# A change to a kernel

A Trainium2 kernel in raw Bass. Each change is traced through the code before it is run; then its result is given, and at the end why.

## The inputs

From the reference program:

~~~python
kernel_name = 'mk_gnn_resnorm_d2_gnn_r8_9c9253'
~~~

The reference program's inputs, by name, type and shape:

~~~text
x: float32 [2500, 256]
src: int32 [82500]
dst: int32 [82500]
edge_attr_3: float32 [82500, 3]
edge_attr_64: float32 [82500, 64]
edge_attr_8: float32 [82500, 8]
edge_weight: float32 [82500]
L0_gnn_fc_w1: float32 [8, 64]
L0_gnn_fc_w2: float32 [64, 320]
L0_gnn_lin_w0: float32 [64, 64]
L0_gnn_lin_w1: float32 [64, 64]
L1_gnn_Wq: float32 [256, 256]
L1_gnn_bq: float32 [256]
L1_gnn_Wk: float32 [256, 256]
L1_gnn_bk: float32 [256]
L1_gnn_Wv: float32 [256, 256]
L1_gnn_bv: float32 [256]
L1_gnn_We: float32 [64, 32]
L1_gnn_be: float32 [32]
L1_gnn_Wo: float32 [256, 256]
L1_gnn_bo: float32 [256]
L1_gnn_ln1_g: float32 [256]
L1_gnn_ln1_b: float32 [256]
L1_gnn_ln2_g: float32 [256]
L1_gnn_ln2_b: float32 [256]
L1_gnn_W1: float32 [256, 1024]
L1_gnn_b1: float32 [1024]
L1_gnn_W2: float32 [1024, 256]
L1_gnn_b2: float32 [256]
L1_gnn_alpha: float32 [1]
L1_gnn_beta: float32 [1]
~~~

## The kernel

This version passes the check below. Parts that the changes do not touch are left out, as marked.

~~~python
from contextlib import ExitStack
import numpy as np
import concourse.bass as bass
from concourse import mybir
F32 = mybir.dt.float32
BF16 = mybir.dt.bfloat16
I32 = mybir.dt.int32
ALU = mybir.AluOpType
ACT = mybir.ActivationFunctionType
AX = mybir.AxisListType
P = 128
NODES = 2500
EDGES = 82500
MUL = 64
D = 4 * MUL
HEADS = 8
DH = D // HEADS
ED = 64
NB = 8
NH = 64
NPATH = 5
FF = 4 * D
FT = FF // 128
# ... lines 24 to 26 left out
CHUNKS = 4
SUPER = CHUNKS * P
BLOCKS = P // HEADS
COLS = -(-(-(-EDGES // P)) // BLOCKS) * BLOCKS
SUPERS = COLS // CHUNKS
EDGES_PAD = COLS * P
NODES_PAD = WINDOWS * P
HALVES = 2 * WINDOWS
SPAN = 64
IDLE = HALVES
TURN = 4
TABLE = -(-(SUPERS * WINDOWS + 2 * TURN) // 512) * 512
MAX_TURNS = TABLE // TURN - 2
FAR = 4096.0
NEG = -1.0e30
FIRST = -3.0e38
TINY = 1.0e-30
SLOTS = 8
RING = 4
BANKS = 2
PARTNERS = 16
GROUP = PARTNERS * P
GROUPS = EDGES_PAD // GROUP
ROW = DH + 2
HEAD = DH + 1
KV = D + HEADS * HEAD
STEP_TABLE = 512 * 21
MAX_STEPS = (EDGES + SLOTS - 1) // SLOTS + WINDOWS
LAPPED = 15
NOBODY = WINDOWS + 1
SORT_CHUNKS = -(-EDGES // P)
BINS = P
class Held:
    pass
def step_of(nc, eng, code_row, i):
    code = eng.value_load(code_row[0:1, bass.ds(i, 1)], min_val=0, max_val=(SUPERS - 1) * SPAN + IDLE)
    sc = nc.s_assert_within(eng.snap(code // SPAN), 0, SUPERS - 1,
                            skip_runtime_bounds_check_because="a step's code holds a super-chunk's number")
# ... lines 65 to 74 stand in the diff
            return ctx.enter_context(nc.sbuf_tensor(name, shape, dt))
        dst_i = sb("dst_i", [P, COLS], I32)
        win_i = sb("win_i", [P, COLS], I32)
        win_f = sb("win_f", [P, COLS])
        pad_far = sb("pad_far", [P, COLS])
        vec = sb("vec", [P, COLS, 3])
        vec2 = sb("vec2", [P, COLS, 3])
        length = sb("length", [P, COLS])
        inv_len = sb("inv_len", [P, COLS])
        win_hi = sb("win_hi", [P, SUPERS])
        win_lo = sb("win_lo", [P, SUPERS])
        hi = sb("hi", [P, 2])
        lo = sb("lo", [P, 2])
        count = sb("count", [P, 2])
        count_i = sb("count_i", [P, 2], I32)
        count0 = sb("count0", [P, 2])
        has = sb("has", [P, 2])
        first = sb("first", [P, 2])
        after = sb("after", [P, 2])
        code_of = sb("code_of", [P, 2])
        iota_step = sb("iota_step", [P, TABLE])
        from_first = sb("from_first", [P, 2, 512])
        member = sb("member", [P, 2, 512])
        code_t = sb("code_t", [1, 512])
        total = sb("total", [1, 2])
        total1 = sb("total1", [1, 1])
        total_i = sb("total_i", [1, 1], I32)
        along = sb("along", [P, COLS + 1], I32)
        falls = sb("falls", [P, COLS])
        fall = sb("fall", [P, 1])
        chunks_f = sb("chunks_f", [1, 1])
        step_blocks = sb("step_blocks", [1, 1], I32)
        blocks_f = sb("blocks_f", [1, 1])
        ps_t = ctx.enter_context(nc.psum_tensor("ps_t", [P, 2, 512], F32))
        ps_n = ctx.enter_context(nc.psum_tensor("ps_n", [P, 512], F32))
        ps_c = ctx.enter_context(nc.psum_tensor("ps_c", [1, 2, 512], F32))
# ... lines 111 to 121 left out
        t_pe = ctx.enter_context(nc.semaphore("t_pe"))
# ... lines 123 to 130 left out
        def _(sp):
# ... lines 132 to 137 left out
            for half in range(2):
# ... lines 139 to 141 left out
                for path, place in enumerate((0, 4, 2, 1, 3)):
                    sp.dma_start(g.w2[half * NH:(half + 1) * NH, half, place * MUL:(place + 1) * MUL],
                                 g.fc_w2[:, path * MUL:(path + 1) * MUL]).then_inc(t_w, 16)
            sp.wait_ge(t_x, 32)
        @block.gpsimd
        def _(pool):
# ... lines 148 to 151 left out
            pool.iota(g.iota_node[:], [[1, (WINDOWS + 1) * P]], base=0, channel_multiplier=0,
# ... lines 153 to 177 left out
        def _(pe):
# ... lines 179 to 187 left out
            pe.matmul(ps_n[:, 8:9], g.ones[:], fall[:], start=True, stop=True, skip_group_check=True)
            pe.matmul(ps_n[0:1, 4:6], g.ones[:, 0:1], count[:], start=True, stop=True,
                      skip_group_check=True).then_inc(t_pe, 1)
            pe.wait_ge(t_blocks, 1)
            blocks = pe.value_load(step_blocks[0:1, 0:1], min_val=1, max_val=TABLE // 512)
            with pe.Fori(0, blocks) as b:
                pe.wait_ge(t_mem, b + 1)
                for row, lhs in ((0, code_of), (1, g.ones)):
                    for c in range(2):
                        mm = pe.matmul(ps_c[:, row, :], lhs[:, c:c + 1], member[:, c, :],
                                       start=(c == 0), stop=(c == 1))
                mm.then_inc(t_made, 1)
        @block.vector
        def _(dve):
            done = [0]
            def then(ins):
                done[0] += 1
                ins.then_inc(t_dve, 1)
# ... lines 206 to 211 left out
            dve.tensor_reduce(win_hi[:], win_f[:].rearrange("p (s c) -> p s c", c=CHUNKS), AX.X,
                              ALU.max).then_inc(t_turn, 1)
            dve.tensor_reduce(win_lo[:], pad_far[:].rearrange("p (s c) -> p s c", c=CHUNKS), AX.X,
# ... lines 215 to 218 left out
            dve.tensor_copy(g.rec[:, :, 0], dst_i[:])
# ... lines 220 to 254 left out
            then(dve.tensor_scalar(total1[:], total1[:], float(TURN - 1), None, ALU.add))
            then(dve.tensor_copy(total_i[:], total1[:]))
            then(dve.tensor_scalar(g.turns[:], total_i[:], TURN.bit_length() - 1, None, ALU.arith_shift_right))
# ... lines 258 to 263 left out
            with dve.Fori(0, blocks) as b:
                steps = iota_step[:, bass.ds(b * 512, 512)]
                for c in range(2):
                    dve.tensor_scalar(from_first[:, c, :], steps, first[:, c:c + 1], None, ALU.is_ge).then_inc(t_from, 1)
                    dve.wait_ge(t_from, b * 2 + c + 1)
                    ins = dve.scalar_tensor_tensor(member[:, c, :], steps, after[:, c:c + 1], from_first[:, c, :],
                                                   ALU.is_lt, ALU.mult)
                ins.then_inc(t_mem, 1)
                dve.wait_ge(t_made, b + 1)
                dve.scalar_tensor_tensor(code_t[:], ps_c[:, 1, :], 2.0, iota_step[0:1, bass.ds(b * 512, 512)], ALU.mult,
                                         ALU.mult).then_inc(t_code, 1)
                dve.wait_ge(t_code, b * 3 + 1)
                dve.scalar_tensor_tensor(code_t[:], ps_c[:, 0, :], float(IDLE), code_t[:], ALU.add,
                                         ALU.add).then_inc(t_code, 1)
                dve.wait_ge(t_code, b * 3 + 2)
                dve.tensor_copy(g.code[:, bass.ds(b * 512, 512)], code_t[:]).then_inc(t_code, 1)
                dve.wait_ge(t_code, b * 3 + 3)
            dve.wait_ge(t_act, 1)
            then(dve.tensor_scalar(length[:], length[:], 1e-9, None, ALU.add))
            then(dve.reciprocal(inv_len[:], length[:]))
            for j in range(3):
                dve.scalar_tensor_tensor(g.rec[:, :, 1 + j], vec[:, :, j], float(np.sqrt(3.0)), inv_len[:],
                                         ALU.mult, ALU.mult)
            dve.wait_ge(t_w, 16 * 2 * (2 + NPATH))
            dve.tensor_scalar(g.w1[:], g.w1[:], 1.0 / float(np.sqrt(NB)), None, ALU.mult)
            out = 1.0 / (np.sqrt(NH) * AVG_NEIGH * np.sqrt(MUL))
            r2, r3 = 1.0 / np.sqrt(2.0), 1.0 / np.sqrt(3.0)
            for path, scale in enumerate((r2, r3 * r2, r3, r3 * r2, r3)):
                cols = g.w2[:, :, path * MUL:(path + 1) * MUL]
                dve.tensor_scalar(cols, cols, float(out * scale), None, ALU.mult)
def stage_messages(nc, g):
    with ExitStack() as ctx:
        def sb(name, shape, dt=F32):
            return ctx.enter_context(nc.sbuf_tensor(name, shape, dt))
        emb = sb("emb", [P, 2, SUPER // 2])
        hid = sb("hid", [2 * NH, 2, SUPER // 2])
        idx = sb("idx", [P, TURN, CHUNKS], I32)
        feat = sb("feat", [P, TURN, CHUNKS, 2, 4, MUL])
# ... lines 302 to 307 stand in the diff
        ps_a = ctx.enter_context(nc.psum_tensor("ps_a", [P, 2, 512], F32))
        m_zero = ctx.enter_context(nc.semaphore("m_zero"))
        m_emb = [ctx.enter_context(nc.semaphore(f"m_emb{u}")) for u in range(2)]
        m_snd = [g.lasting.enter_context(nc.semaphore(f"m_snd{u}")) for u in range(TURN)]
        m_hps = ctx.enter_context(nc.semaphore("m_hps"))
        m_hid = ctx.enter_context(nc.semaphore("m_hid"))
        m_w = ctx.enter_context(nc.semaphore("m_w"))
        m_idx = ctx.enter_context(nc.semaphore("m_idx"))
# ... lines 316 to 328 stand in the diff
            turns = sp.value_load(g.turns[0:1, 0:1], min_val=0, max_val=MAX_TURNS)
            sp.wait_ge(m_zero, 1)
            def load(i, u):
                sc, _w = step_of(nc, sp, g.code, i)
                sp.wait_ge(m_hps, i + 1)
                at = (u % 2) * NH
                sp.dma_start(emb[at:at + 2 * NB, u // 2 % 2, :],
                             g.emb_t[:, bass.ds(sc * (SUPER // 2), SUPER // 2)]).then_inc(m_emb[u % 2], 16)
            load(0, 0)
            load(1, 1)
            with sp.Fori(0, turns) as t:
                for u in range(TURN):
                    load(t * TURN + u + 2, u + 2)
        @block.gpsimd
        def _(pool):
            turns = pool.value_load(g.turns[0:1, 0:1], min_val=0, max_val=MAX_TURNS)
            def senders(i, u):
                sc, _w = step_of(nc, pool, g.code, i)
                pool.wait_ge(m_prod, i + 1)
                pool.tensor_copy(idx[:, u, :], g.src_i[:, bass.ds(sc * CHUNKS, CHUNKS)]).then_inc(m_idx, 1)
            def gather(i, u):
                pool.wait_ge(m_idx, i + 1)
                pool.sem_inc(g.asked, 1)
                for c in range(CHUNKS):
                    pool.indirect_dma_start(
                        out=feat[:, u, c, 0, :, :].rearrange("p a b -> p (a b)"), out_offset=None, in_=g.x_rows,
                        in_offset=bass.IndirectOffsetOnAxis(ap=idx[:, u, c:c + 1], axis=0),
# ... lines 356 to 367 stand in the diff
            act.dma_start(g.rows[EDGES_PAD:, :].rearrange("(p e) r -> p (e r)", p=P),
                          bass.AP(g.ef_t.tensor, 0, [[COLS * ROW, P], [1, COLS * ROW]])).then_inc(m_spare, 16)
            def prepare(i, u, landed):
                sc, _w = step_of(nc, act, g.code, i)
                act.activation(rec_a[:, u % 2, :, :], g.rec[:, bass.ds(sc * CHUNKS, CHUNKS), :],
                               ACT.Copy).then_inc(m_reca, 1)
                act.wait_ge(m_hps, i + 3)
                act.activation(hid[:, u % 2, :], ps_h[:, u % 2, 0:SUPER // 2], ACT.Silu).then_inc(m_hid, 1)
                act.wait_ge(m_reca, i + 1)
                act.wait_ge(m_snd[u % TURN], landed)
                act.wait_ge(m_prod, i + 1)
                for c in range(CHUNKS):
                    for j in range(3):
                        ins = act.activation(vsh[:, u % TURN, c, j, :, :], feat[:, u % TURN, c, 0, :, :], ACT.Copy,
                                             scale=rec_a[:, u % 2, c, 1 + j:2 + j])
                ins.then_inc(m_vsh, 1)
            prepare(0, 0, 16 * CHUNKS)
            with act.Fori(0, turns) as t:
                for u in range(1, TURN + 1):
                    prepare(t * TURN + u, u, (t + 1 + u // TURN) * (16 * CHUNKS))
            act.wait_ge(m_spare, 16)
        @block.tensor
        def _(pe):
            turns = pe.value_load(g.turns[0:1, 0:1], min_val=0, max_val=MAX_TURNS)
            def hidden_pair(u, landed):
                pe.wait_ge(m_emb[0], landed)
                pe.wait_ge(m_emb[1], landed)
                for step in range(2):
                    rows = slice(step * NH, (step + 1) * NH)
                    pe.matmul(ps_h[:, step, 0:SUPER // 2], g.w1[rows, :], emb[rows, u // 2 % 2, :], start=True, stop=True,
                              skip_group_check=True).then_inc(m_hps, 1)
            def weights(i, u):
                pe.wait_ge(m_hid, i + 1)
                for c in (0, 2, 1, 3):
                    half, at = c // 2, (c % 2) * P
                    rows = slice(half * NH, (half + 1) * NH)
                    mm = pe.matmul(ps_w[:, c, 0:NPATH * MUL], hid[rows, u % 2, at:at + P], g.w2[rows, half, :],
                                   start=True, stop=True, skip_group_check=True)
                    mm.then_inc(m_w, 1)
            hidden_pair(0, 16)
            weights(0, 0)
            pe.wait_ge(m_clear, 2)
            with pe.Fori(0, turns) as t:
                for u in range(TURN):
                    i = t * TURN + u
                    pe.wait_ge(m_prod, i + 1 + TURN)
                    weights(i + 1, u + 1)
# ... lines 415 to 428 stand in the diff
            dve.sem_inc(m_prod, TURN)
            dve.sem_inc(m_used, 2)
            dve.sem_inc(m_acc, 1)
            dve.memset(emb[:], 0.0).then_inc(m_zero, 1)
            dve.memset(msg[:, :, :, 3 * D:], 1.0).then_inc(m_clear, 1)
            dve.memset(ps_a[:], 0.0).then_inc(m_clear, 1)
            dve.wait_ge(m_clear, 2)
            turns = dve.value_load(g.turns[0:1, 0:1], min_val=0, max_val=MAX_TURNS)
            def add_sums(i, u, w):
                dve.wait_ge(m_acc, i + 1)
                dve.tensor_tensor(g.sums[:, bass.ds(w + 1, 1), :], g.sums[:, bass.ds(w + 1, 1), :],
                                  ps_a[:, u % 2:u % 2 + 1, 0:D + 1], ALU.add).then_inc(m_acc, 1)
            with dve.Fori(0, turns) as t:
                for u in range(TURN):
                    i = t * TURN + u
                    sc, w = step_of(nc, dve, g.code, i)
                    if u < 2:
                        _sc, w_before = step_of(nc, dve, g.code_before, i)
                    else:
                        w_before = earlier.pop(0)
                    if u == 0:
                        earlier = []
                    earlier.append(w)
                    v, f = vsh[:, u], feat[:, u]
                    at = lambda row, part: v.offset + row * D + part * MUL
# ... lines 454 to 479 stand in the diff
                i = turns * TURN + k
                _sc, w_before = step_of(nc, dve, g.code_before, i)
                dve.wait_ge(m_used, i + 1)
                add_sums(i, k, w_before)
def stage_order(nc, g):
    with ExitStack() as ctx:
        def sb(name, shape, dt=F32):
            return ctx.enter_context(nc.sbuf_tensor(name, shape, dt))
        deg = sb("deg", [P, WINDOWS])
        beside = sb("beside", [P, WINDOWS])
        bin_of = sb("bin_of", [P, WINDOWS])
        equal = sb("equal", [P, WINDOWS, BINS], BF16)
        above = sb("above", [P, WINDOWS, BINS], BF16)
        above_f = sb("above_f", [P, BINS])
        above_n = sb("above_n", [P, BINS], BF16)
        ahead = sb("ahead", [P, WINDOWS, BINS], BF16)
        strict = sb("strict", [P, P])
        strict_b = sb("strict_b", [P, P], BF16)
        ones_b = sb("ones_b", [P, P], BF16)
        hit = sb("hit", [P, WINDOWS, BINS])
        rank_f = sb("rank_f", [P, WINDOWS])
        so_far = sb("so_far", [P, WINDOWS])
        prior = sb("prior", [P, WINDOWS])
        first = sb("first_edge", [P, WINDOWS, 4])
        pad_first = sb("pad_first", [1, 4])
        shift = sb("shift_r", [P, 1])
        src_f = sb("src_f", [P, COLS])
        lin_w = sb("lin_w", [P, 6, P])
        lin_s = sb("lin_s", [P, 6, P], I32)
        ps_r = ctx.enter_context(nc.psum_tensor("ps_rank", [P, 5, 512], F32))
        ps_l = ctx.enter_context(nc.psum_tensor("ps_lin", [P, 2, 512], F32))
        ps_p = ctx.enter_context(nc.psum_tensor("ps_first", [P, 512], F32))
        r_dve = ctx.enter_context(nc.semaphore("r_dve"))
        r_bins = ctx.enter_context(nc.semaphore("r_bins"))
        r_prior = ctx.enter_context(nc.semaphore("r_prior"))
        r_turn = ctx.enter_context(nc.semaphore("r_turn"))
# ... lines 516 to 545 left out
        def _(pe):
# ... lines 547 to 554 left out
            for k in range(5):
                four = equal[:, 4 * k:4 * k + 4, :].rearrange("p a b -> p (a b)")
                pe.matmul(ps_r[:, k, :], strict_b[:], four, start=True, stop=False, skip_group_check=True)
            pe.wait_ge(r_bins, 3)
            for k in range(5):
                pe.matmul(ps_r[:, k, :].rearrange("p (a b) -> p a b", a=4), ones_b[:],
                          above_n[:].rearrange("p (a b) -> p a b", a=1).broadcast_to([P, 4, BINS]),
                          start=False, stop=False, skip_group_check=True)
# ... lines 563 to 566 left out
            for k in range(5):
                four = ahead[:, 4 * k:4 * k + 4, :].rearrange("p a b -> p (a b)")
                mm = pe.matmul(ps_r[:, k, :], ones_b[:], four, start=False, stop=True, skip_group_check=True)
            mm.then_inc(r_rank, 1)
# ... lines 571 to 574 left out
        def _(dve):
            done = [0]
            def then(ins):
                done[0] += 1
                ins.then_inc(r_dve, 1)
                dve.wait_ge(r_dve, done[0])
            bins = g.count512[:, 0:BINS].rearrange("p (a b) -> p a b", a=1).broadcast_to([P, WINDOWS, BINS])
            mine = bin_of[:].rearrange("p (w b) -> p w b", b=1).broadcast_to([P, WINDOWS, BINS])
# ... lines 583 to 591 left out
            dve.tensor_tensor(equal[:], bins, mine, ALU.is_equal).then_inc(r_bins, 1)
# ... lines 593 to 624 left out
def stage_project(nc, g):
    SETS = GROUPS // 2 + 1
    APART = GROUPS - SETS
    with ExitStack() as ctx:
        def sb(name, shape, dt=F32):
            return ctx.enter_context(nc.sbuf_tensor(name, shape, dt))
# ... lines 631 to 656 left out
        rows = sb("rows", [P, 2, 2, PARTNERS, ROW])
        ps_a = ctx.enter_context(nc.psum_tensor("ps_a2", [P, 512], F32))
        ps_u = ctx.enter_context(nc.psum_tensor("ps_u", [P, 512], F32))
        ps_n = ctx.enter_context(nc.psum_tensor("ps_n2", [P, 512], F32))
        ps_q = ctx.enter_context(nc.psum_tensor("ps_q", [P, 512], F32))
        ps_kv = ctx.enter_context(nc.psum_tensor("ps_kv", [P, 512], F32))
        ps_e = ctx.enter_context(nc.psum_tensor("ps_e", [P, 2, 512], F32))
# ... lines 664 to 696 left out
        def _(sp):
            def edge_features(s, u):
                for n in range(2):
                    group = g.ef_t[:, bass.ds((s + n * APART) * GROUP, GROUP)].rearrange("f (j h e) -> f j h e", j=2, h=2)
# ... lines 701 to 703 left out
            def store_rows(s, u, half):
                sp.dma_start(g.rows[bass.ds((s + half * APART) * GROUP, GROUP), :].rearrange("(p c) r -> p (c r)", p=P),
                             rows[:, u, half].rearrange("p c r -> p (c r)")).then_inc(p_rst[u], 16)
            def window(w, u, last):
                sp.wait_ge(p_xn, w + 1)
                sp.dma_start(xw[:, u, :], g.x_rows[bass.ds(w * P + 2 * P, P), :]).then_inc(p_x[u], 16)
# ... lines 710 to 712 left out
                at = bass.ds(w * P, P)
                sp.wait_ge(p_rows, w + 2)
                sp.sem_inc(g.asked, 1)
# ... lines 716 to 725 left out
            sp.dma_start(be[:], g.be.rearrange("(a d) -> a d", a=1).broadcast_to([P, DH])).then_inc(p_w, 16)
            for n, w in enumerate(g.w_qkv):
                sp.dma_start(w_qkv[:, :, n * D:(n + 1) * D], w.rearrange("(k p) n -> p k n", p=P)).then_inc(p_w, 16)
            for n, b in enumerate(g.b_qkv):
                sp.dma_start(bias[:, n * D:(n + 1) * D],
                             b.rearrange("(a d) -> a d", a=1).broadcast_to([P, D])).then_inc(p_w, 16)
# ... lines 732 to 751 left out
        def _(pool):
# ... lines 753 to 758 left out
            def put_x1(w, u):
                pool.tensor_copy(to[:, u:u + 1], g.rank_i[:, bass.ds(w, 1)]).then_inc(p_to, 1)
                pool.wait_ge(p_to, w + 1)
                pool.wait_ge(p_x1, w + 1)
                pool.sem_inc(g.asked, 1)
# ... lines 764 to 766 left out
            def put_q(w, u):
                pool.wait_ge(p_q, w + 2)
                pool.sem_inc(g.asked, 1)
# ... lines 770 to 791 left out
        def _(act):
# ... lines 793 to 795 left out
            def set_out(w):
                half = P // 2
                act.wait_ge(p_turn, w + 1)
                act.activation(agg[:], g.sums[:, bass.ds(w * 2 + 1, 1), 0:D].rearrange("p a d -> p (a d)"), ACT.Copy)
                act.activation(beside[0:half, :], g.sums[0:half, bass.ds(w * 2 + 2, 1), 0:D].rearrange("p a d -> p (a d)"),
                               ACT.Copy)
                act.activation(beside[half:, :], g.sums[half:, bass.ds(w * 2, 1), 0:D].rearrange("p a d -> p (a d)"),
# ... lines 803 to 810 left out
            def edge_data(s, u):
                pair = bass.ds(s, APART + 1)
                act.activation(rows[:, u, :, :, DH], ew_g[:, pair, :][:, ::APART, :], ACT.Copy)
                act.activation(rows[:, u, :, :, DH + 1].bitcast(I32), src_g[:, pair, :][:, ::APART, :],
# ... lines 815 to 821 left out
            with act.Fori(0, WINDOWS // 2) as t:
                for u in range(2):
# ... lines 824 to 826 left out
                    for k in range(2):
                        ins = act.activation(xn_t[:, k, :], ps_n[:, k * P:(k + 1) * P], ACT.Identity,
                                             bias=shift[:, k:k + 1], scale=gain[:, k:k + 1])
                    ins.then_inc(p_xnt, 1)
# ... lines 831 to 835 left out
        def _(pe):
            pe.sem_inc(p_eva, 2)
            def turn_sums(w):
                pe.wait_ge(p_agg, w + 1)
                for k in range(2):
                    cols = slice(k * P, (k + 1) * P)
                    pe.matmul(ps_a[:, cols], agg[:, cols], g.ident[:], start=True, stop=False, skip_group_check=True)
                    mm = pe.matmul(ps_a[:, cols], beside[:, cols], g.swap[:], start=False, stop=True, skip_group_check=True)
                mm.then_inc(p_turn, 1)
            def update(w):
                pe.wait_ge(p_aggt, w + 1)
                for k in range(2):
                    mm = pe.matmul(ps_u[:, k * P:(k + 1) * P], agg_t[:, k, :], g.lin[:, k, :], start=True,
                                   stop=True, skip_group_check=True)
                mm.then_inc(p_upd, 1)
            def edge_parts(s, u, bank):
                pe.wait_ge(p_eva, s * 2 + bank + 1)
                for j in range(2):
                    half = ef[:, u, bank, j * 512:(j + 1) * 512].rearrange("f (e c) -> f c e", c=PARTNERS)
                    mm = pe.matmul(ps_e[j * 2 * DH:(j + 1) * 2 * DH, bank, :].rearrange("p (c e) -> p c e", c=PARTNERS),
                                   w_e[:], half, start=True, stop=True, skip_group_check=True)
                mm.then_inc(p_ep, 1)
# ... lines 858 to 863 left out
            with pe.Fori(0, WINDOWS // 2) as t:
                for u in range(2):
                    w = t * 2 + u
                    pe.wait_ge(p_xn, w + 1)
                    for k in range(2):
                        mm = pe.transpose(ps_n[:, k * P:(k + 1) * P], xn[:, k * P:(k + 1) * P], g.ident[:])
                    mm.then_inc(p_turn2, 1)
# ... lines 871 to 879 left out
                    for k in range(2):
                        mm = pe.matmul(ps_q[:, 0:D], xn_t[:, k, :], w_qkv[:, k, 0:D], start=(k == 0), stop=(k == 1))
                    mm.then_inc(p_qkv, 1)
                    edge_parts(w + 1, (u + 1) % 2, 1)
        @block.vector
        def _(dve):
# ... lines 886 to 895 left out
            def norms(w, u, landed):
                link = [w * NORMS]
                def then(ins):
                    link[0] = link[0] + 1
                    ins.then_inc(p_norm, 1)
# ... lines 901 to 905 left out
                for n, (of, to) in enumerate(((y[:], x1[:, u, :]), (x1[:, u, :], xn[:]))):
# ... lines 907 to 911 left out
                    ins = dve.tensor_scalar(to, of, mv[:, n, 0:1], rstd[:, n:n + 1], ALU.subtract, ALU.mult)
                    if n == 0:
                        then(ins)
                        dve.sem_inc(p_x1, 1)
                ins.then_inc(p_xn, 1)
            def edge_parts(s, u, bank):
                dve.wait_ge(p_ep, s * 2 + bank + 1)
                dve.transpose(rows[:, u, bank, :, 0:DH],
# ... lines 920 to 923 left out
            dve.tensor_tensor(keys, keys, be[:].rearrange("p (a d) -> p a d", a=1).broadcast_to([P, HEADS, DH]),
# ... lines 925 to 945 left out
def stage_ready(nc, g):
    with ExitStack() as ctx:
        def sb(name, shape, dt=F32):
            return ctx.enter_context(nc.sbuf_tensor(name, shape, dt))
# ... lines 950 to 954 left out
        after = sb("after2", [WINDOWS, 1])
        past = sb("past", [WINDOWS, 512])
        fours = sb("fours", [WINDOWS, 128])
        late = sb("late", [WINDOWS, 1])
# ... lines 959 to 990 left out
        d_after = ctx.enter_context(nc.semaphore("d_after"))
        d_blocks = ctx.enter_context(nc.semaphore("d_blocks"))
        d_past = ctx.enter_context(nc.semaphore("d_past"))
        d_win = ctx.enter_context(nc.semaphore("d_win"))
# ... lines 995 to 1007 left out
        def _(sp):
# ... lines 1009 to 1014 left out
            for tile, b, n in ((g.b_o, g.bo, D), (g.b_2, g.b2, D), (g.alpha_s, g.alpha, 1), (g.beta_s, g.beta, 1)):
                sp.dma_start(tile[:], b.rearrange("(a d) -> a d", a=1).broadcast_to([P, n])).then_inc(d_q, 16)
# ... lines 1017 to 1020 left out
            with sp.Fori(0, chunks) as i:
                sp.wait_ge(d_done, i + 1)
                sp.dma_start(dst_c[:], g.dst_row[bass.ds(i * P + 1, P)].rearrange("(p a) -> p a", a=1)).then_inc(d_chunk, 16)
                sp.dma_start(row_c[:], g.rows[bass.ds(i * P, P), :]).then_inc(d_chunk, 16)
            sp.wait_ge(d_q, 32 + 16 * 10)
        @block.gpsimd
        def _(pool):
            pool.memset(g.acc[:], 0.0)
            chunks = pool.value_load(g.sort_chunks[0:1, 0:1], min_val=1, max_val=SORT_CHUNKS)
            with pool.Fori(0, chunks) as i:
                pool.wait_ge(d_node, i + 1)
                pool.sem_inc(g.asked, 1)
# ... lines 1033 to 1036 left out
                pool.sem_inc(g.asked, 1)
                pool.indirect_dma_start(
                    out=g.rows, out_offset=bass.IndirectOffsetOnAxis(ap=pos_i[:], axis=0),
# ... lines 1040 to 1046 left out
        def _(pe):
# ... lines 1048 to 1050 left out
            pe.matmul(ps_s[0:1, 8:9], steps[:], g.ones[0:WINDOWS, 0:1], start=True, stop=True,
                      skip_group_check=True).then_inc(d_after, 1)
            pe.wait_ge(d_blocks, 1)
            blocks = pe.value_load(blocks_i[0:1, 0:1], min_val=1, max_val=STEP_TABLE // 512)
            with pe.Fori(0, blocks) as b:
                pe.wait_ge(d_past, b * 2 + 1)
                pe.sem_inc(g.asked, 1)
                pe.matmul(ps_b[:], g.ones[0:WINDOWS, 0:1], past[:], start=True, stop=True).then_inc(d_win, 1)
                pe.wait_ge(d_past, b * 2 + 2)
                pe.sem_inc(g.asked, 1)
                pe.matmul(ps_s[0:1, 128:256], g.ones[0:WINDOWS, 0:1], lap[:], start=True, stop=True,
                          skip_group_check=True).then_inc(d_win, 1)
# ... lines 1063 to 1067 left out
        def _(dve):
            done = [0]
            def then(ins):
                done[0] += 1
                ins.then_inc(d_dve, 1)
# ... lines 1073 to 1107 left out
            then(dve.tensor_scalar(late[:], g.node[0:WINDOWS, 0:1], 4.0, None, ALU.mult))
            then(dve.tensor_tensor(late[:], late[:], after[:], ALU.max))
            then(dve.tensor_scalar(late[:], late[:], 2.5, None, ALU.add))
# ... lines 1111 to 1117 left out
            with dve.Fori(0, blocks) as b:
                dve.tensor_scalar(past[:], g.count512[0:WINDOWS, :], after[:], None, ALU.is_ge).then_inc(d_past, 1)
                dve.tensor_scalar(lap[:], fours[:], late[:], None, ALU.subtract).then_inc(d_link, 1)
# ... lines 1121 to 1124 left out
                dve.tensor_scalar(late[:], late[:], 512.0, None, ALU.subtract).then_inc(d_link, 1)
# ... lines 1126 to 1128 left out
                dve.tensor_copy(g.step_window[:, bass.ds(b * 512 + 1, 512)], ps_b[:]).then_inc(d_link, 1)
                dve.wait_ge(d_win, b * 2 + 2)
                dve.tensor_scalar(g.lap_window[:, bass.ds(b * 128 + 2, 128)], ps_s[0:1, 128:256], float(NOBODY), None,
# ... lines 1132 to 1137 left out
            with dve.Fori(0, chunks) as i:
                link = [i * LINKS]
                def step(ins):
                    link[0] = link[0] + 1
                    ins.then_inc(d_sort, 1)
# ... lines 1143 to 1153 left out
                step(dve.tensor_scalar(same[:], ps_d[:, 0:P], node[:], None, ALU.is_equal))
# ... lines 1155 to 1166 left out
            dve.sem_inc(g.asked, 1)
def stage_attend(nc, g):
    with ExitStack() as ctx:
        def sb(name, shape, dt=F32):
            return ctx.enter_context(nc.sbuf_tensor(name, shape, dt))
# ... lines 1172 to 1184 left out
        ps_o = ctx.enter_context(nc.psum_tensor("ps_sum", [P, BANKS, 512], F32))
        ps_q = ctx.enter_context(nc.psum_tensor("ps_query", [P, RING, 2, D], F32))
# ... lines 1187 to 1203 left out
        ps_a = ctx.enter_context(nc.psum_tensor("ps_att", [P, 512], F32))
        ps_f = ctx.enter_context(nc.psum_tensor("ps_ff", [P, 512], F32))
        w_pe = ctx.enter_context(nc.semaphore("w_pe"))
# ... lines 1207 to 1225 left out
        v_sum = ctx.enter_context(nc.semaphore("v_sum"))
# ... lines 1227 to 1233 left out
        HALF = SLOTS // 2
        LINKS = 5
        LEAD = RING - 1
        def window_of(eng, i):
            return eng.value_load(g.step_window[0:1, bass.ds(i, 1)], min_val=0, max_val=WINDOWS)
        def done_window(eng, i):
            return eng.value_load(g.lap_window[0:1, bass.ds(i, 1)], min_val=0, max_val=NOBODY)
        @block.sync
        def _(sp):
            whole = sp.value_load(g.laps_but_one[0:1, 0:1], min_val=1, max_val=MAX_LAPS)
            with sp.Fori(0, whole) as t:
                out = done_window(sp, t + 2)
                sp.wait_ge(w_pe, t * 4 + 4)
                sp.dma_start(x1[:], g.x1_rows[bass.ds(out * P, P), :]).then_inc(w_x1, 16)
        @block.gpsimd
        def _(pool):
# ... lines 1250 to 1253 left out
            def edges(u):
                pool.indirect_dma_start(
                    out=edge_f[:, u].rearrange("p s r -> p (s r)"), out_offset=None, in_=g.rows,
# ... lines 1257 to 1296 left out
        def _(act):
# ... lines 1298 to 1300 left out
            def point(i, u, w):
                mine = g.state[:, bass.ds(w, 1), :].rearrange("p a c -> p (a c)")
# ... lines 1303 to 1310 left out
            def query(u, w):
                act.activation(ps_q[:, u, 1, :], g.q[:, bass.ds(w, 1), :].rearrange("p a d -> p (a d)"), ACT.Copy)
# ... lines 1313 to 1320 left out
            def keep(i, u):
                w = window_of(act, i)
                act.activation(g.acc[:, bass.ds(w, 1), :].rearrange("p a d -> p (a d)"), ps_o[:, u % BANKS, 0:HEADS * HEAD],
# ... lines 1324 to 1347 left out
            def gelu(f):
                at_f = f % HALF
# ... lines 1350 to 1357 left out
            def attention_out(t):
                act.wait_ge(w_pe, t * 4 + 5)
                act.activation(att_t[:].rearrange("p a b -> p (a b)"), ps_a[:, 0:D], ACT.Copy)
                for f in range(HALF):
                    ins = gelu(f)
                ins.then_inc(w_act, 1)
            def deviations(t):
                act.wait_ge(w_pe, t * 4 + 6)
                for f in range(HALF, FT):
# ... lines 1367 to 1393 left out
        def _(pe):
            whole = pe.value_load(g.laps_but_one[0:1, 0:1], min_val=1, max_val=MAX_LAPS)
            pe.sem_inc(w_pe, 4)
            def step(k, u):
# ... lines 1398 to 1400 left out
                for half in range(2):
                    pe.wait_ge(v_msg, k * 2 + half + 1)
                    for s in range(half * HALF, (half + 1) * HALF):
                        mm = pe.matmul(out, g.ident[:], kv[:, u, s, D:], start=(s == 0), stop=False,
                                       skip_group_check=True)
                    mm.then_inc(v_used, 1)
                pe.wait_ge(v_kept, k + 1)
                pe.matmul(out, g.ident[:], kept[:, u % BANKS, :], start=False, stop=True,
                          skip_group_check=True).then_inc(v_sum, 1)
            def hidden(fs):
                for f in fs:
                    at_f = f % HALF
                    for n in range(2):
                        mm = pe.matmul(ps_f[:, at_f * P:(at_f + 1) * P], g.w_1[:, n, f * P:(f + 1) * P], xn_t[:, n, :],
                                       start=(n == 0), stop=(n == 1), skip_group_check=True)
                return mm
            def turn_attention(t):
                pe.wait_ge(w_act, t * 3 + 1)
                hidden(range(HALF))
                pe.wait_ge(w_dve, t * 3 + 4)
                for n in range(2):
                    mm = pe.transpose(ps_a[:, n * P:(n + 1) * P], att[:, n * P:(n + 1) * P], g.ident[:])
                mm.then_inc(w_pe, 1)
            def project(t):
                pe.wait_ge(w_act, t * 3 + 2)
                hidden(range(HALF, FT))
                for n in range(2):
                    pe.matmul(ps_a[:, D:], att_t[:, n, :], g.w_o[:, n, :], start=(n == 0), stop=False,
                              skip_group_check=True)
                pe.matmul(ps_a[:, D:], g.ident[:], g.b_o[:], start=False, stop=False, skip_group_check=True)
                pe.wait_ge(w_x1, t * 16 + 16)
                pe.matmul(ps_a[:, D:], g.ident[:], x1[:], start=False, stop=True,
                          skip_group_check=True).then_inc(w_pe, 1)
            def output(t):
                pe.matmul(ps_f[:, 0:D], g.ident[:], g.b_2[:], start=True, stop=False, skip_group_check=True)
                pe.matmul(ps_f[:, 0:D], g.ident[:], both[:], start=False, stop=False, skip_group_check=True)
                for f in range(FT):
                    mm = pe.matmul(ps_f[:, 0:D], gel[:, f, :], g.w_2[:, f, :], start=False, stop=(f == FT - 1),
                                   skip_group_check=True)
                return mm
# ... lines 1441 to 1443 left out
            def turn_normed(t):
                pe.wait_ge(w_dve, t * 3 + 6)
                pe.matmul(ps_a[:, D:], g.ident[:], x1[:], start=False, stop=True, skip_group_check=True)
                for n in range(2):
                    mm = pe.transpose(ps_a[:, n * P:(n + 1) * P], xn[:, n * P:(n + 1) * P], g.ident[:])
                mm.then_inc(w_pe, 1)
# ... lines 1450 to 1457 left out
        def _(dve):
# ... lines 1459 to 1477 left out
            def keys(k, t, u):
                dve.wait_ge(v_kv[u], (t + 1) * (16 * SLOTS))
                rows = kv[:, u, :, 0:D].rearrange("p s (h d) -> p s h d", h=HEADS)
                part = ps_q[:, u, 0, :].rearrange("p (s a d) -> p s a d", s=SLOTS, a=1)
                dve.wait_ge(v_query, k + 1)
                dve.tensor_tensor(rows, rows, part.broadcast_to([P, SLOTS, HEADS, DH]), ALU.add).then_inc(v_own, 1)
            def scores(k, u):
                rows = kv[:, u, :, 0:D]
                s = score[:, u, 0:SLOTS, :]
                dve.wait_ge(v_own, k * 6 + 1)
                dve.tensor_tensor(rows, rows, ps_q[:, u, 1:2, :].broadcast_to([P, SLOTS, D]),
                                  ALU.mult).then_inc(v_own, 1)
                dve.wait_ge(v_own, k * 6 + 2)
                dve.tensor_reduce(s, rows.rearrange("p s (h d) -> p s h d", h=HEADS), AX.X, ALU.add).then_inc(v_own, 1)
                dve.wait_ge(v_own, k * 6 + 3)
                dve.tensor_tensor(s, s, edge_f[:, u, :, DH:DH + 1].broadcast_to([P, SLOTS, HEADS]),
# ... lines 1494 to 1496 left out
                dve.scalar_tensor_tensor(s, beyond[:, u, :].rearrange("p (s a) -> p s a", a=1).broadcast_to([P, SLOTS, HEADS]),
# ... lines 1498 to 1503 left out
                dve.tensor_tensor(every, every, top[:, u:u + 1, :].broadcast_to([P, SLOTS + 1, HEADS]),
                                  ALU.subtract).then_inc(v_arg, 1)
            def values(k, u):
                by = ps_q[:, u, 0, 0:SLOTS * HEADS].rearrange("p (s h a) -> p s h a", s=SLOTS, a=1)
                dve.wait_ge(v_exp, k + 1)
                for half in range(2):
                    slots = slice(half * HALF, (half + 1) * HALF)
                    vals = kv[:, u, slots, D:].rearrange("p s (h d) -> p s h d", h=HEADS)[:, :, :, 0:DH]
                    dve.tensor_tensor(vals, vals, by[:, slots].broadcast_to([P, HALF, HEADS, DH]),
# ... lines 1513 to 1516 left out
                dve.tensor_tensor(by_head(kept[:, u % BANKS, :]), by_head(ps_o[:, (u - 1) % BANKS, 0:HEADS * HEAD]),
                                  fade[:, u, :].rearrange("p (h d) -> p h d", d=1).broadcast_to([P, HEADS, HEAD]),
                                  ALU.mult).then_inc(v_kept, 1)
            def divide(t):
                out = done_window(dve, t + 2)
                heads = g.acc[:, bass.ds(out, 1), :].rearrange("p a (h d) -> p (a h) d", h=HEADS)
# ... lines 1523 to 1527 left out
                dve.scalar_tensor_tensor(att[:].rearrange("p (h d) -> p h d", h=HEADS),
                                         heads[:, :, 0:DH], g.has[:, bass.ds(out, 1)],
                                         den[:].rearrange("p (h d) -> p h d", d=1).broadcast_to([P, HEADS, DH]),
# ... lines 1531 to 1537 left out
            def norms(t):
# ... lines 1539 to 1545 left out
                dve.tensor_copy(to[:], g.ids[:, bass.ds(out, 1)])
# ... lines 1547 to 1566 left out
def stage_output(nc, g):
    LEFT = WINDOWS - LAPPED
    HALF = FT // 2
    with ExitStack() as ctx:
        def sb(name, shape, dt=F32):
            return ctx.enter_context(nc.sbuf_tensor(name, shape, dt))
# ... lines 1573 to 1589 left out
        ps_a = ctx.enter_context(nc.psum_tensor("ps_a6", [P, 512], F32))
        ps_o = ctx.enter_context(nc.psum_tensor("ps_o", [P, 512], F32))
        ps_n = ctx.enter_context(nc.psum_tensor("ps_n6", [P, 512], F32))
        ps_f = ctx.enter_context(nc.psum_tensor("ps_f", [P, FT, P], F32))
        ps_y = ctx.enter_context(nc.psum_tensor("ps_y", [P, 512], F32))
# ... lines 1595 to 1619 left out
        def _(pool):
            for w in range(LEFT):
                pool.wait_ge(o_res, w + 1)
                pool.sem_inc(g.asked, 1)
# ... lines 1624 to 1628 left out
        def _(act):
# ... lines 1630 to 1632 left out
            def normed_out(w):
                act.wait_ge(o_turn2, w + 1)
                for k in range(2):
                    ins = act.activation(xn_t[:, k, :], ps_n[:, k * P:(k + 1) * P], ACT.Identity,
                                         bias=g.ln2_shift[:, k:k + 1], scale=g.ln2_gain[:, k:k + 1])
                ins.then_inc(o_xnt, 1)
            def gelu(w, half):
                act.wait_ge(o_ff, w * 2 + half + 1)
                for f in range(half * HALF, (half + 1) * HALF):
                    ins = act.activation(gel[:, f, :], ps_f[:, f, :], ACT.Gelu, bias=g.b1_s[:, f:f + 1])
                ins.then_inc(o_gel, 1)
# ... lines 1644 to 1661 left out
        def _(pe):
            def turn_attention(w):
                pe.wait_ge(o_att, w + 1)
                for k in range(2):
                    mm = pe.transpose(ps_a[:, k * P:(k + 1) * P], att[:, k * P:(k + 1) * P], g.ident[:])
                mm.then_inc(o_turn, 1)
            def project(w):
                pe.wait_ge(o_attt, w + 1)
                for k in range(2):
                    mm = pe.matmul(ps_o[:, 0:D], att_t[:, k, :], g.w_o[:, k, :], start=(k == 0), stop=(k == 1))
                mm.then_inc(o_o, 1)
            def turn_normed(w):
                pe.wait_ge(o_xn, w + 1)
                for k in range(2):
                    mm = pe.transpose(ps_n[:, k * P:(k + 1) * P], xn[:, k * P:(k + 1) * P], g.ident[:])
                mm.then_inc(o_turn2, 1)
            def hidden(half):
                for f in range(half * HALF, (half + 1) * HALF):
                    for k in range(2):
                        mm = pe.matmul(ps_f[:, f, :], g.w_1[:, k, f * P:(f + 1) * P], xn_t[:, k, :],
                                       start=(k == 0), stop=(k == 1), skip_group_check=True)
                mm.then_inc(o_ff, 1)
            def output(fs):
                for f in fs:
                    mm = pe.matmul(ps_y[:, 0:D], gel[:, f, :], g.w_2[:, f, :], start=(f == 0), stop=(f == FT - 1),
                                   skip_group_check=True)
                return mm
# ... lines 1689 to 1691 left out
            for w in range(LEFT):
# ... lines 1693 to 1702 left out
                output(range(HALF))
                pe.wait_ge(o_gel, w * 2 + 2)
                output(range(HALF, FT - 2))
# ... lines 1706 to 1709 left out
        def _(dve):
# ... lines 1711 to 1720 left out
            def divide(w):
# ... lines 1722 to 1727 left out
                dve.scalar_tensor_tensor(att[:].rearrange("p (h d) -> p h d", h=HEADS),
                                         heads[:, :, 0:DH], g.has[:, LAPPED + w:LAPPED + w + 1],
                                         den[:].rearrange("p (h d) -> p h d", d=1).broadcast_to([P, HEADS, DH]),
                                         ALU.mult, ALU.mult).then_inc(o_att, 1)
            def attention(w, u):
                link = [w * FIRST]
                def then(ins):
                    link[0] = link[0] + 1
                    ins.then_inc(o_first, 1)
# ... lines 1737 to 1747 left out
            for w in range(LEFT):
                u = w % 2
                link = [w * LAST]
                def then(ins):
                    link[0] = link[0] + 1
                    ins.then_inc(o_last, 1)
# ... lines 1754 to 1765 left out
def build(nc, g):
# ... lines 1767 to 1769 left out
    g.rows = nc.dram_tensor("rows_e", (2 * EDGES_PAD, ROW), F32).ap()
# ... lines 1771 to 1774 left out
    with ExitStack() as ctx:
        g.lasting = ctx
        g.asked = ctx.enter_context(nc.semaphore("asked"))
        def sb(name, shape, dt=F32, within=ctx):
            return within.enter_context(nc.sbuf_tensor(name, shape, dt))
# ... lines 1780 to 1789 left out
        with ExitStack() as messages:
# ... lines 1791 to 1793 left out
            with ExitStack() as edges:
                g.iota_node = sb("iota_node", [P, (WINDOWS + 1) * P], within=edges)
                codes = sb("codes", [1, TABLE + 2], I32, within=edges)
                g.codes = codes
                g.code, g.code_last, g.code_before = codes[:, 2:TABLE + 2], codes[:, 1:TABLE + 1], codes[:, 0:TABLE]
# ... lines 1799 to 1801 left out
                g.rec = sb("rec", [P, COLS, 4], within=edges)
                g.w1 = sb("w1", [P, 2 * NH], within=edges)
                g.w2 = sb("w2", [2 * NH, 2, NPATH * MUL], within=edges)
# ... lines 1805 to 1842 left out
def by_half(a):
    rows = by_feature(a)
    return np.ascontiguousarray(rows.reshape(len(rows), SUPERS, 2, SUPER // 2).transpose(2, 0, 1, 3)
                                .reshape(2 * len(rows), EDGES_PAD // 2))
def kernel(**inputs):
    import concourse.bacc as bacc
    from concourse.bass_utils import run_bass_kernel_spmd
    order = np.concatenate([np.arange(MUL)] + [MUL + 3 * np.arange(MUL) + j for j in range(3)])
# ... lines 1851 to 1917 left out
~~~

## The check

Each version is built for the chip and then run in the instruction-level simulator with its race detector on. The run must end, and the outputs must be finite and agree with the reference within bounds. A version can fail by a data race, a semaphore race, a deadlock, NaN or inf, wrong values, a read of memory that it has not written, or a refusal by the build. The simulator fills memory that was never written with NaN and refuses most reads of bytes that still belong to an earlier tile.

## Change 1, to the kernel above

~~~diff
--- before.py
+++ after.py
@@ -65,10 +65,6 @@
     w = nc.s_assert_within(eng.snap(code % SPAN), 0, IDLE,
                            skip_runtime_bounds_check_because="a step's code holds a window's number")
     return sc, w
-def one_hots(dve, g, out, sc, w):
-    nodes = g.iota_node[:, bass.ds(w * (P // 2), P)].rearrange("p (a n) -> p a n", a=1).broadcast_to([P, CHUNKS, P])
-    receivers = g.rec[:, bass.ds(sc * CHUNKS, CHUNKS), 0:1].broadcast_to([P, CHUNKS, P])
-    return dve.tensor_tensor(out, nodes, receivers, ALU.is_equal)
 def stage_tables(nc, g):
     with ExitStack() as ctx:
         def sb(name, shape, dt=F32):
@@ -302,6 +298,8 @@
         rec_a = sb("rec_a", [P, 2, CHUNKS, 4])
         vsh = sb("vsh", [P, TURN, CHUNKS, 3, 4, MUL])
         hot = sb("hot", [P, 2, CHUNKS, P])
+        nodes = sb("nodes_m", [P, P])
+        whose = sb("whose_m", [P, CHUNKS])
         msg = sb("msg", [P, 2, CHUNKS, 3 * D + 1])
         ps_h = ctx.enter_context(nc.psum_tensor("ps_h", [2 * NH, 2, 512], F32))
         ps_w = ctx.enter_context(nc.psum_tensor("ps_w", [P, CHUNKS, 512], F32))
@@ -316,13 +314,14 @@
         m_reca = ctx.enter_context(nc.semaphore("m_reca"))
         m_vsh = ctx.enter_context(nc.semaphore("m_vsh"))
         m_cross = ctx.enter_context(nc.semaphore("m_cross"))
-        m_dot = ctx.enter_context(nc.semaphore("m_dot"))
         m_prod = ctx.enter_context(nc.semaphore("m_prod"))
         m_used = ctx.enter_context(nc.semaphore("m_used"))
+        m_hot = ctx.enter_context(nc.semaphore("m_hot"))
         m_clear = ctx.enter_context(nc.semaphore("m_clear"))
         m_acc = ctx.enter_context(nc.semaphore("m_acc"))
         m_spare = ctx.enter_context(nc.semaphore("m_spare"))
         block = ctx.enter_context(nc.Block())
+        HALF = CHUNKS // 2
         @block.sync
         def _(sp):
             sp.sem_inc(m_hps, 2)
@@ -356,12 +355,28 @@
                     ).then_inc(m_snd[u], 16)
                     if c == 1:
                         senders(i + 1, (u + 1) % TURN)
+            def receivers(i, u):
+                sc, w = step_of(nc, pool, g.code, i)
+                pool.wait_ge(m_used, i + 1)
+                pool.sem_inc(g.asked, 1)
+                pool.wait_ge(m_hot, i * 3 + 3)
+                pool.sem_inc(g.asked, 1)
+                pool.tensor_copy(nodes[:], g.iota_node[:, bass.ds(w * (P // 2), P)]).then_inc(m_hot, 1)
+                pool.tensor_copy(whose[:], g.rec[:, bass.ds(sc * CHUNKS, CHUNKS), 0]).then_inc(m_hot, 1)
+                pool.wait_ge(m_hot, i * 3 + 5)
+                pool.sem_inc(g.asked, 1)
+                for c in range(CHUNKS):
+                    ins = pool.tensor_scalar(hot[:, u % 2, c, :], nodes[:], whose[:, c:c + 1], None, ALU.is_equal)
+                ins.then_inc(m_hot, 1)
             senders(0, 0)
             for u in range(TURN - 1):
                 gather(u, u)
+            pool.sem_inc(m_hot, 3)
+            receivers(0, 0)
             with pool.Fori(0, turns) as t:
                 for u in range(TURN):
                     gather(t * TURN + u + TURN - 1, (u + TURN - 1) % TURN)
+                    receivers(t * TURN + u + 1, u + 1)
         @block.scalar
         def _(act):
             turns = act.value_load(g.turns[0:1, 0:1], min_val=0, max_val=MAX_TURNS)
@@ -415,14 +430,16 @@
                     if u % 2 == 0:
                         hidden_pair(u + 2, t * (16 * TURN // 2) + 16 * (u // 2 + 2))
                     out = ps_a[:, u % 2, :]
+                    pe.wait_ge(m_hot, i * 3 + 6)
                     for c in range(CHUNKS):
                         rows = msg[:, u % 2, c]
                         pe.matmul(out[:, 0:D + 1], hot[:, u % 2, c, :], rows[:, 2 * D:3 * D + 1], start=(c == 0),
                                   stop=False, skip_group_check=True)
-                        pe.matmul(out[:, 0:D], hot[:, u % 2, c, :], rows[:, D:2 * D], start=False, stop=False,
-                                  skip_group_check=True)
-                        mm = pe.matmul(out[:, MUL:D], hot[:, u % 2, c, :], rows[:, MUL:D], start=False,
+                        mm = pe.matmul(out[:, 0:D], hot[:, u % 2, c, :], rows[:, D:2 * D], start=False,
                                        stop=(c == CHUNKS - 1), skip_group_check=True)
+                        if c < HALF:
+                            pe.matmul(out[:, MUL:D], hot[:, u % 2, c, :], rows[:, MUL:D], start=False, stop=False,
+                                      skip_group_check=True)
                     mm.then_inc(m_used, 1)
         @block.vector
         def _(dve):
@@ -454,26 +471,28 @@
                     cut = lambda offset, step: bass.AP(v.tensor, offset, [v.ap[0], [3 * D, CHUNKS], [step, 2], [1, MUL]])
                     dot = f[:, :, 1, 0, :]
                     dve.wait_ge(m_used, i + 1)
-                    one_hots(dve, g, hot[:, u % 2], sc, w)
                     add_sums(i, u, w_before)
                     dve.wait_ge(m_vsh, i + 1)
-                    dve.tensor_tensor(dot, v[:, :, 0, 1, :], v[:, :, 1, 2, :], ALU.add).then_inc(m_dot, 1)
+                    dve.tensor_tensor(dot, v[:, :, 0, 1, :], v[:, :, 1, 2, :], ALU.add).then_inc(m_cross, 1)
                     dve.tensor_tensor(f[:, :, 1, 1, :], v[:, :, 2, 2, :], v[:, :, 1, 3, :], ALU.subtract)
                     dve.tensor_tensor(f[:, :, 1, 2:4, :], cut(at(0, 3), D - 2 * MUL), cut(at(2, 1), MUL - 2 * D),
                                       ALU.subtract).then_inc(m_cross, 1)
-                    dve.wait_ge(m_dot, i * 2 + 1)
-                    dve.tensor_tensor(dot, dot, v[:, :, 2, 3, :], ALU.add).then_inc(m_dot, 1)
+                    dve.wait_ge(m_cross, i * 4 + 1)
+                    dve.tensor_tensor(dot, dot, v[:, :, 2, 3, :], ALU.add).then_inc(m_cross, 1)
                     m = msg[:, u % 2, :, 0:3 * D].rearrange("p c (a b d) -> p c a b d", a=3, b=4)
                     wt = ps_w[:, :, 0:NPATH * MUL].rearrange("p c (a b) -> p c a b", a=NPATH)
                     dve.wait_ge(m_w, i * CHUNKS + CHUNKS)
                     dve.tensor_tensor(m[:, :, 0, 1:4, :], wt[:, :, 4:5, :].broadcast_to([P, CHUNKS, 3, MUL]),
                                       v[:, :, :, 0, :], ALU.mult)
                     dve.tensor_tensor(m[:, :, 1, 1:4, :], wt[:, :, 2:3, :].broadcast_to([P, CHUNKS, 3, MUL]),
-                                      f[:, :, 0, 1:4, :], ALU.mult)
-                    dve.wait_ge(m_cross, i + 1)
+                                      f[:, :, 0, 1:4, :], ALU.mult).then_inc(m_cross, 1)
+                    late = msg[:, u % 2, HALF:, :]
+                    dve.wait_ge(m_cross, i * 4 + 4)
+                    dve.tensor_tensor(late[:, :, D + MUL:2 * D], late[:, :, D + MUL:2 * D], late[:, :, MUL:D], ALU.add)
+                    dve.wait_ge(m_cross, i * 4 + 2)
                     dve.tensor_tensor(m[:, :, 2, 1:4, :], wt[:, :, 3:4, :].broadcast_to([P, CHUNKS, 3, MUL]),
                                       f[:, :, 1, 1:4, :], ALU.mult)
-                    dve.wait_ge(m_dot, i * 2 + 2)
+                    dve.wait_ge(m_cross, i * 4 + 3)
                     dve.tensor_tensor(m[:, :, 1:3, 0, :], wt[:, :, 0:2, :], f[:, :, :, 0, :],
                                       ALU.mult).then_inc(m_prod, 1)
             for k in range(2):
~~~

### Trace

1. The hunks in order.
   - `one_hots`, a DVE `tensor_tensor` is_equal into `hot[:, u % 2]`, is removed.
   - SBUF gains `nodes` [128,128] F32 (512 B per partition) and `whose` [128,4] F32 (16 B).
   - Semaphore `m_dot` goes and `m_hot` comes. `HALF = CHUNKS // 2` = 2.
   - Pool gains `receivers(i, u)`: two copies and four `tensor_scalar` into `hot`, with waits on `m_used` and `m_hot`. It is called once before the loop and once per step inside it.
   - PE waits on `m_hot`. The third matmul per chunk runs only for c = 0, 1, and `stop` moves to the second matmul.
   - DVE: `m_dot` is folded into `m_cross`, now 4 increments per step. An in-place add on `late` = `msg[:, u % 2, 2:, :]` is new.

2. Names and space. `HALF` is set before any engine body runs. `one_hots` has no other printed caller. Growth is 528 B; some global tiles are left out, so the total cannot be formed. The semaphore count is unchanged (one out, one in).

3. Is each new Pool operand legal, and written before its first read? `nodes`, `whose`, `hot`, `g.iota_node` and `g.rec` are all SBUF, so the PSUM ban for GpSimd is not touched. `g.iota_node` is filled by `pool.iota`, and `g.rec[:, :, 0]` by `dve.tensor_copy(g.rec[:, :, 0], dst_i[:])`, both in the tables stage. The DVE `one_hots` read the same two sources. The scalar `whose[:, c:c + 1]` is a [128,1] F32 pointer. Whether Pool's tensor_scalar takes is_equal the Trainium skill does not say; no printed line speaks against it. This leaves some build risk.

4. Bounds. `w` is at most IDLE = HALVES = 40 (WINDOWS = 20 for 2500 nodes). The slice starts at 40*64 = 2560 and ends at 2688 = 21*128, exactly the tile's width. `sc` is at most SUPERS-1 = 163, so columns end at 656 = COLS. The last call is i = turns*4. The Pool's own `senders` already reads `g.code` up to turns*4+3, so index turns*4 lies inside.

5. `m_hot` by hand. `pool.sem_inc(m_hot, 3)` gives 3.
   - Step 0: wait 3, copies take it to 4 and 5, wait 5, four tensor_scalars, the last takes it to 6.
   - Step 1: wait 6, then 7, 8, wait 8, then 9. PE waits i*3+6: 6 for i = 0, 9 for i = 1.
   - Step 10: Pool waits 33, ends at 36; PE waits 36.
   
   Only Pool increments it. Can PE's 6 be reached before `hot` is complete? The first three tensor_scalars carry no increment. Each Q7 core works through its queue in order, and an instruction completes only when all eight cores are done, so the fourth's increment implies the earlier three have finished on every core. That closes it.

6. Pool read-after-write between consecutive instructions. The skill page on GPSIMD warns that consecutive Pool instructions are no barrier between cores. Here `pool.wait_ge(m_hot, i * 3 + 5)` stands between the copies and their readers. The next overwrite of `nodes` waits for i*3+3, which is the previous step's last tensor_scalar. The four tensor_scalars write disjoint `c` slices. Closed.

7. `hot` write-after-read. Pool waits `m_used >= i + 1`. DVE starts it at 2, and PE adds 1 per step after its last matmul. For i = 2 the wait is 3, meaning PE step 0 is done with `hot[:, 0]`. For i = 7 the wait is 8: steps 0..5 are done, and step 5 was the last to read buffer 1. Call parity: inside the loop `receivers(t*4+u+1, u+1)`, and u = 3 gives 4 % 2 = 0 with i = 4. Right.
   Could a PE increment stand in for DVE's initial 2? PE's first `m_used` follows its wait for `m_prod >= 5`, which needs DVE's product of step 0, issued after `dve.sem_inc(m_used, 2)`. So the initial 2 always comes first.

8. Does Pool's longer queue make a cycle? In iteration i Pool runs gather(i+3), inside it senders(i+4), which waits `m_prod >= i + 5`, with 4 at the start: DVE product i. Product i needs PE step i-2 (`m_used >= i+1`), `m_w` for step i and `vsh` for step i.
   - PE i-2 needs hot(i-2), issued in iteration i-3.
   - `m_w` for step i comes from PE iteration i-1 through `weights(i, ...)`, which stands before that iteration's `m_hot` wait. Entering it needs product i-1 and PE i-2 issued. `hid` for i follows act's prepare(i-1), whose gather was issued long before.
   - `vsh` for i needs gather(i), issued in iteration i-3 or before the loop.
   
   Then receivers(i+1) waits `m_used >= i+2`, meaning PE step i-1, which needs hot(i-1), from iteration i-2, and weights(i). None of these waits for something Pool has yet to issue.
   At the start, senders(1..3) wait `m_prod` 2, 3, 4, all met by the initial 4, and receivers(0) needs `m_used` 1. No cycle.

9. DVE `m_cross`, step i, base 4i: first `dot` add +1; the subtractions, the last +2; the second `dot` add +3, after waiting 4i+1; the `m[:, :, 1, 1:4]` product +4. The waits come as 4i+1, 4i+4, 4i+2, 4i+3. All increments are DVE's own and DVE's queue is strict FIFO, so no other increment meets them early. The two waits after 4i+4 are simply already met. At step 0 the values are 1 to 4; at step 5 they are 21 to 24.

10. The in-place `late` add. It reads columns MUL:D (product 0, no increment) and D+MUL:2D (product 1, +4). The skill page on VectorE warns that DRAIN does not make a same-engine read safe, so a wait is required: `dve.wait_ge(m_cross, i * 4 + 4)` is on the later product, behind which product 0 finishes in FIFO order. The writes that follow touch 2D+MUL:3D, D:D+MUL and 2D:2D+MUL, none overlapping `late`'s columns. PE sees the sum after `m_prod`, incremented by the last DVE op, in order. `msg` reuse is guarded by DVE's `m_used >= i+1`, still in place.

11. The algebra. Formerly every chunk added hot·rows[D:2D] into out[0:D] and hot·rows[MUL:D] into out[MUL:D]. For c = 2, 3 the rows now hold rows[D+MUL:2D] + rows[MUL:D], and column MUL of out receives source column D+MUL: aligned. For c = 0, 1 the third matmul stays. Nothing is counted twice. `start=(c == 0)` still sits on the matmul covering all D+1 columns, and at c = 3 `mm` is the last one issued, so `m_used` signals the whole step.

12. Removed ordering. PE once got `hot` through `m_prod`; the `m_hot` wait replaces it, before the first matmul on `hot`. At the tail Pool writes `hot[:, 0]` for i = turns*4, which PE never reads; PE step turns*4-2 is done by `m_used >= turns*4+1`. Act likewise runs a surplus prepare for turns*4. These are engine instructions, not DMAs, and the `nc.Block()` ends behind them; its exit code is not printed.

13. Weighing. The riskiest new access is Pool's write of `hot` against PE's reads, closed by `pool.wait_ge(m_used, i + 1)` one way and `pe.wait_ge(m_hot, i * 3 + 6)` the other. Next is the `late` add, closed by the wait for i*4+4. What remains is the acceptance of Pool's is_equal and unseen SBUF room. The forecast is a pass.

Verdict before the run: it passes the check (chance of passing: 85 in 100).

### Result

The version passed the check. It also gave the right result on a Trainium2 chip.

## Why change 1 passed

A near version failed with a data race:

~~~text
RaceCondition: Single-core race (core 0)
WRITE(nodes_m) without proper synchronization with prior op READ(nodes_m) which is Pool instruction #45, but this WRITE is only synchronized with Pool instructions through #41.
Prior Instruction I-629 :  PL TensorScalarPtr out=[dt.float32@hot_set+384:[[1024, 128], [1, 128]]] in=[dt.float32@nodes_m_set:[[128, 128], [1, 128]], dt.float32@whose_m_set+3:[[4, 128], [1, 1]]] op0=AluOpType.is_equal reverse0=False op1=AluOpType.bypass reverse1=False apply_transpose=False is_tensor_scalar_addr=False is_scalar_tensor_tensor=False is_tensor_tensor_scan=False negate_second_output=False  update:S[m_hot]++1
[cut]
~~~

From that version to this one:

~~~diff
--- before.py
+++ after.py
@@ -360,7 +360,9 @@
                 pool.wait_ge(m_used, i + 1)
                 pool.sem_inc(g.asked, 1)
+                pool.wait_ge(m_hot, i * 3 + 3)
+                pool.sem_inc(g.asked, 1)
                 pool.tensor_copy(nodes[:], g.iota_node[:, bass.ds(w * (P // 2), P)]).then_inc(m_hot, 1)
                 pool.tensor_copy(whose[:], g.rec[:, bass.ds(sc * CHUNKS, CHUNKS), 0]).then_inc(m_hot, 1)
-                pool.wait_ge(m_hot, i * 3 + 2)
+                pool.wait_ge(m_hot, i * 3 + 5)
                 pool.sem_inc(g.asked, 1)
                 for c in range(CHUNKS):
@@ -370,4 +372,5 @@
             for u in range(TURN - 1):
                 gather(u, u)
+            pool.sem_inc(m_hot, 3)
             receivers(0, 0)
             with pool.Fori(0, turns) as t:
@@ -428,5 +431,5 @@
                         hidden_pair(u + 2, t * (16 * TURN // 2) + 16 * (u // 2 + 2))
                     out = ps_a[:, u % 2, :]
-                    pe.wait_ge(m_hot, i * 3 + 3)
+                    pe.wait_ge(m_hot, i * 3 + 6)
                     for c in range(CHUNKS):
                         rows = msg[:, u % 2, c]
~~~

The easiest place to break is the single-buffered scratch pair `nodes` and `whose`. `hot` alternates over `u % 2`, but every `receivers` call overwrites the same `nodes[:]`. The wait `pool.wait_ge(m_used, i + 1)` cannot protect it: it shows PE step i-2 done, while the previous call's `tensor_scalar` reads belong to step i-1.

The line that protects it is `pool.wait_ge(m_hot, i * 3 + 3)`, placed before the copies. With `pool.sem_inc(m_hot, 3)` at the start, step i-1 ends at i*3+3, on its last `tensor_scalar`.

The near version lacks that wait. Its message names WRITE(nodes_m) against READ(nodes_m) by Pool #45, I-629, whose output `hot_set+384` is buffer 0, c = 3. The write is synchronized only through #41, likely the `whose` copy that `pool.wait_ge(m_hot, i * 3 + 2)` covered. The unnamed write is likely the next call's `tensor_copy(nodes[:], ...)`. The other two differing hunks shift the counts by the initial 3, so PE waits for `i * 3 + 6`.

The deciding rule, from the message, is that the checker wants a wait or an explicit drain even between two Pool instructions when the later one writes what the earlier one reads. The DVE `late` add is kept right by `dve.wait_ge(m_cross, i * 4 + 4)`; the VectorE page says DRAIN does not cover that read.

The trace in hindsight. The forecast was right. Step 6 decided it: "The next overwrite of `nodes` waits for i*3+3, which is the previous step's last tensor_scalar" is exactly what the near version lacks. Step 13 ranked `hot` and `late` as riskiest and left `nodes` out, though step 6 had closed it. The run settles step 3's doubt about Pool's is_equal with a pointer scalar and step 2's unformed space total. Steps 2 and 4 leaned on left-out lines (global tiles, the value of WINDOWS), and step 12 on the unprinted block exit. The near version on a chip: not run.

To carry over. When work moves to Pool with a single-buffered scratch tile, check that each overwrite waits for the last reader of the previous step, since a wait on the consumer of the double-buffered result, here `m_used`, lags too far to cover it.
